# A change to a kernel

A Trainium2 kernel in raw Bass. Each change is traced through the code before it is run; then its result is given, and at the end why.

## The inputs

From the reference program:

~~~python
kernel_name = 'mk_seq_postln_d1_jaxref_r8_4d3ddc'
~~~

The reference program's inputs, by name, type and shape:

~~~text
L0_attn_x: float32 [16, 512, 128]
L0_attn_Wq: float32 [128, 128]
L0_attn_Wk: float32 [128, 128]
L0_attn_Wv: float32 [128, 128]
L0_attn_Wo: float32 [128, 128]
L0_attn_bo: float32 [128]
L0_ffn_gamma: float32 [128]
L0_ffn_beta: float32 [128]
L0_ffn_Wg: float32 [8, 128]
L0_ffn_W1: float32 [8, 128, 512]
L0_ffn_b1: float32 [8, 512]
L0_ffn_W2: float32 [8, 512, 128]
L0_ffn_b2: float32 [8, 128]
~~~

## The kernel

This version passes the check below. Parts that the changes do not touch are left out, as marked.

~~~python
from contextlib import ExitStack
import math
import concourse.bass as bass
from concourse import mybir
F32 = mybir.dt.float32
F32R = mybir.dt.float32r
BF16 = mybir.dt.bfloat16
I32 = mybir.dt.int32
ALU = mybir.AluOpType
ACT = mybir.ActivationFunctionType
AX = mybir.AxisListType
P = 128
# ... lines 13 to 17 left out
class At:
    def __init__(self, value, parity, loop):
        self.value, self.parity, self.loop = value, parity % 2, loop
    def plus(self, k):
        return At(self.value + k, self.parity + k, self.loop)
    def exists(self, n):
        return self.loop or 0 <= self.value < n
# ... lines 25 to 28 left out
def need(eng, sem, per, b, n, passed=None):
# ... lines 30 to 34 left out
def build_program(nc, x, wq, wk, wv, wo, bo, gamma, beta, wg, w1, b1, w2, b2, out):
    NB, S, D = x.shape
    E, _, F = w1.shape
    NH = D // HD
    QB = S // P
    FC = F // P
    T = NB * S
    TOPK = 2
    FIRST = (0, NB - 5, NB)
# ... lines 44 to 46 left out
    TILES = [n * TOPK // P + E - 1 for n in SEG]
    TILE0 = [0, TILES[0]]
# ... lines 49 to 51 left out
    GH = 4
    UNITS = 3 * NH // 2
    AUNITS = 3 * NH // 2
    ROUTE = 18
    LATE = 2
    RING = 12
    WEIGHTS = 6
    assert (S, D, NH, QB, FC, E) == (512, 128, 16, 4, 4, 8) and NB % 2 == 0
    x_rows = x.rearrange("b s d -> (b s) d")
    out_rows = out.rearrange("b s d -> (b s) d")
    rows_d = nc.dram_tensor("rows_d", (BASE[1] + E * REG[1] + E * P, ROW), F32, kind="Internal").ap()
    y_d = nc.dram_tensor("y_d", (T * TOPK, D), F32, kind="Internal").ap()
    qk_d = nc.dram_tensor("qk_d", (2, 2, NH // 2, 2 * HD, 8, S), BF16, kind="Internal").ap()
# ... lines 65 to 67 left out
    with ExitStack() as ctx:
        def sb(name, shape, dt=F32):
# ... lines 70 to 73 left out
        def sem(name):
            if name not in sems:
                sems[name] = ctx.enter_context(nc.semaphore(name))
            return sems[name]
        kside = sb("kside", [P, 2, NH // 2, S], BF16)
# ... lines 79 to 93 left out
        x2 = sb("x2", [P, QB, D])
        xc = sb("xc", [P, QB, D])
# ... lines 96 to 103 left out
        ident = sb("ident", [P, P])
# ... lines 105 to 133 left out
        gates = sb("gates", [P, NB * QB, TOPK])
        dest_i = sb("dest_i", [P, QB, TOPK], I32)
        dest = sb("dest", [P, QB, TOPK])
        w1_s = sb("w1_s", [P, E, F])
        w2_s = qarea[:, 0:16].rearrange("p r n -> p (r n)").bitcast(F32).rearrange("p (e c d) -> p e c d", e=E, c=FC)
        w1_t = sb("w1_t", [P, 2, F])
        b1_s = sb("b1_s", [P, E, FC])
        b1_r = sb("b1_r", [E * FC, P])
        b2_b = xin[:, 0:2].rearrange("p a q d -> p (a q) d")
        xs = sb("xs", [P, RING, ROW])
# ... lines 144 to 150 stand in the diff
        cnt = sb("cnt", [1, 2, 6, E])
        cnt_i = sb("cnt_i", [1, 2, 3, E], I32)
        flat = probs[:, :, :].rearrange("p r n -> p (r n)")
        fill = [t[:, :, :].rearrange("p q d -> p (q d)").bitcast(BF16).rearrange("p (r n) -> p r n", r=2)
                for t in (x2, xc)]
        past_i = sb("past_i", [P, 2, 2 * QB], I32)
        past_f = sb("past_f", [P, 2, 2 * QB])
        y_t = flat[:, 0:8 * S].rearrange("p (r n) -> p r n", r=4)
        x2_t = flat[:, 8 * S:12 * S].rearrange("p (r n) -> p r n", r=4)
        z_t, o_t = (flat[:, 4 * S * k:4 * S * (k + 1)].rearrange("p (r q d) -> p r q d", r=4, q=QB) for k in (3, 4))
        zst = sb("zst", [P, 4, QB, 6])
        zmv = sb("zmv", [P, 4, QB, 2])
        zrs = sb("zrs", [P, 4, 6, QB])
        ring = pb("ring", [P, 3, 2, 512])
        ps_s = ring[:, 0]
# ... lines 166 to 188 left out
        IN_TURN = [MISC[h] for h in sorted(MISC)]
        HALF = P // 2
# ... lines 191 to 194 left out
        def freed(stage):
            return sem("freed_" + stage)
        def iterations(eng, body, first=-1):
            for i in range(first, NB + 3):
# ... lines 199 to 204 stand in the diff
        def expert_steps(i, h):
            if i.loop or i.value < NB or (i.value == NB and h < 5):
# ... lines 207 to 213 stand in the diff
        def copied(n):
            if n < TILE0[1]:
                return sem("xst_ready"), n + 1
            return sem("xst_late"), n + 1 - TILE0[1]
        def last_stage(n, part):
            return LAST_AT.index(n - part) if n - part in LAST_AT else None
        def times(r, n):
            return (n - r + RING - 1) // RING
# ... lines 222 to 231 left out
        def load_heads(queue, t, w, done):
            for k in range(2):
                for p2 in range(2):
                    n = (8 * k + 4 * p2) * HD
                    of = w[:, 64 * k:64 * k + 64].rearrange("r (j p d) -> r p j d", j=GH, p=2)[:, p2]
                    queue.dma_start(t[:, n:n + GH * HD].rearrange("r (j d) -> r j d", j=GH), of).then_inc(
# ... lines 238 to 242 left out
        def store_side(sp, b, what, part):
# ... lines 244 to 251 left out
            of = (qparts, kparts)[what][:, part]
            sp.dma_start(to, of.unsqueeze(1).broadcast_to([P, 3 - part, S])).then_inc(sem(f"{name}_stored{part}"), 16)
        def place_side(sp, b, what, k):
# ... lines 255 to 261 left out
            of = qk_d[b.parity, what].rearrange("m y k n -> (y k) m n")
            sp.dma_start(to[:, 4 * k:4 * k + 4], of[:, 4 * k:4 * k + 4]).then_inc(sem(f"{name}_placed{k}"), 16)
# ... lines 264 to 275 left out
        def body_sp(sp, i):
            nxt, prev, ahead = i.plus(1), i.plus(-1), i.plus(2)
            if nxt.exists(NB):
                need(sp, sem("scores_ready"), UNITS, i, 0, sem("sp_passed"))
# ... lines 280 to 298 left out
        def prepare_experts(sp, e):
# ... lines 300 to 304 left out
            sp.dma_start(w1_s[:, e], w1[e]).then_inc(sem("experts_in"), 16)
# ... lines 306 to 311 left out
        def store_x2(sp, b):
            if not b.exists(NB):
                return
            need(sp, sem("x2_ready"), 1, b, 1, sem("sp_passed"))
            sp.dma_start(x2_d[bass.ds(b.value, 1)].rearrange("a p n -> (a p) n"),
                         x2[:, :, :].rearrange("p q d -> p (q d)")).then_inc(sem("x2_stored"), 16)
# ... lines 318 to 332 left out
        def _(sp):
            sp.dma_start(xin[:, 0], x_rows[0:S, :].rearrange("(i p) d -> p i d", p=P)).then_inc(sem("x_in0"), 16)
# ... lines 335 to 338 left out
            sp.dma_start(wo_s[:], wo).then_inc(sem("weights_in"), 16)
            load_x(sp, At(-1, 1, False))
            first = At(0, 0, False)
# ... lines 342 to 347 left out
            for t, w in ((bo_b, bo), (gam_b, gamma), (bet_b, beta)):
                sp.dma_start(t[:], w.unsqueeze(0).broadcast_to([P, D])).then_inc(sem("weights_in"), 16)
            sp.dma_start(wgt[:, :], wg.rearrange("e d -> d e"),
                         allow_slow_non_contiguous=True).then_inc(sem("weights_in"), 16)
            sp.dma_start(b1_r[:, :], b1.rearrange("e (c p) -> (e c) p", p=P)).then_inc(sem("weights_in"), 16)
# ... lines 353 to 355 left out
            def load_experts(part):
                if part == 0:
                    sp.wait_ge(freed("wo"), NB - 2)
                    sp.dma_start(b2_b, b2.unsqueeze(0).broadcast_to([P, E, D])).then_inc(sem("experts_in"), 16)
                else:
                    sp.wait_ge(sem("experts_out"), 16 * E)
                    for side in "qk":
                        for part in range(3):
                            sp.wait_ge(sem(f"{side}_stored{part}"), 16 * NB)
# ... lines 365 to 371 stand in the diff
                k = segment(m)
                if m == TILE0[k]:
                    sp.wait_ge(sem("plan_ready"), k + 1)
                    sp.wait_ge(sem("rows_sent"), 16 * TOPK * QB * FIRST[k + 1])
                    sp.wait_ge(sem("pad_tiles"), 16 * (2 * E + E * (k + 1)))
                if m >= RING:
                    sp.wait_ge(sem(f"sent{m % RING}"), 16 * (m // RING))
                row = sp.value_load(plan_i[0:1, 0, m:m + 1], min_val=0, max_val=BASE[1] + E * REG[1] + E * P - P)
                sp.dma_start(xs[:, m % RING, :], rows_d[bass.ds(row, P), :]).then_inc(sem(f"tile_in{m % RING}"), 16)
            AHEAD = 8
            def body(i):
                if not i.loop and i.value == NB - 1:
                    load_experts(0)
# ... lines 385 to 391 stand in the diff
                        if h == 13:
                            store_x2(sp, i.plus(-2))
                        if h == 9:
                            store_attention(sp, i.plus(-1))
                        if h == 10:
                            load_attention(sp, i.plus(-1))
# ... lines 398 to 402 left out
            def load_last(b):
# ... lines 404 to 407 left out
                if b == 0:
                    sp.wait_ge(sem("x2_stored"), 16 * FIRST[1])
                if b >= 4:
                    sp.wait_ge(sem("z_done"), b - 3)
                sp.dma_start(y_t[:, b % 4], y_d[b * S * TOPK:(b + 1) * S * TOPK, :].rearrange(
                    "(p i) d -> p (i d)", p=P)).then_inc(sem(f"y_in{b % 4}"), 16)
                if not FIRST[1] <= b < FIRST[1] + 4:
                    load_x2(b)
            def load_x2(b):
                if b == FIRST[1]:
                    sp.wait_ge(sem("x2_stored"), 16 * NB)
                if b >= 4:
# ... lines 420 to 431 stand in the diff
                if b is not None:
                    store_last(b)
                b = last_stage(n, 2)
                if b is not None and (b + 4 < FIRST[1] or FIRST[1] <= b < NB - 4):
                    load_last(b + 4)
                b = last_stage(n, 3)
                if b is not None and b < FIRST[1] <= b + 4:
                    load_x2(b + 4)
                if n == NT + 1:
                    for b in range(FIRST[1], FIRST[1] + 4):
# ... lines 442 to 447 stand in the diff
            def link(ins):
                chain[0] += 1
                ins.then_inc(sem("pool_chain"), 1)
                pool.wait_ge(sem("pool_chain"), chain[0])
            pool.iota(past_i[:, 0], pattern=[[1, 2 * QB]], base=2 * P, channel_multiplier=-2).then_inc(
                sem("past_rows"), 1)
            link(pool.memset(ident[:], 0.0))
            pool.affine_select(out=ident[:], in_=ident[:], pattern=[[-1, P]], compare_op=ALU.not_equal, fill=1.0,
# ... lines 456 to 513 left out
            def body(i):
                nxt, prev, rb, late = i.plus(1), i.plus(-1), i.plus(-2), i.plus(-3)
                for h in range(NH):
                    if i.exists(NB):
                        need(pool, sem("exp_done"), UNITS, i, 3 * (h // 2) + 2 + h % 2, sem("pool_passed"))
# ... lines 519 to 533 left out
                    if nxt.exists(NB) and h == 10:
                        need(pool, ready("xT"), 1, nxt, 1, sem("pool_passed"))
                        if i.value < 0:
                            pool.wait_ge(sem("weights_in"), 16 * WEIGHTS)
                        x_of = xin[:, nxt.value % 4]
                        pool.tensor_tensor(x_of, x_of, across(bo_b[:], QB), ALU.add).then_inc(sem("xbo_ready"), 1)
                    if prev.exists(NB) and h == (15 if i.value == NB - 1 else 14):
                        need(pool, sem("x2_ready"), 1, prev, 0, sem("pool_passed"))
                        need(pool, sem("xc_ready"), 1, prev, 0, sem("pool_passed"))
# ... lines 543 to 547 left out
            def send_rows(b, n):
# ... lines 549 to 551 left out
                if n == 0:
                    need(pool, sem("rows_sent"), 16 * TOPK * QB, b, 0, sem("pool_passed"))
# ... lines 554 to 558 left out
            def send(n):
# ... lines 560 to 562 left out
                pool.indirect_dma_start(
                    y_d, bass.IndirectOffsetOnAxis(ap=xs[:, n % RING, D:D + 1].bitcast(I32), axis=0),
                    ys[:, n % RING, :], None, bounds_check=T * TOPK - 1,
                    oob_is_err=False).then_inc(sem(f"sent{n % RING}"), 16)
# ... lines 567 to 585 left out
            def make_rows(pool, b, part):
                if part == 0:
                    need(pool, sem("xc_ready"), 1, b, 1, sem("pool_passed"))
                    pool.tensor_tensor(xc[:], xc[:], across(gam_b[:], QB), ALU.mult).then_inc(sem("xn_steps"), 1)
                if part == 1:
                    need(pool, ready("nT"), 1, b.plus(-1), 0, sem("pool_passed"))
                    need(pool, sem("rows_sent"), 16 * TOPK * QB, b, -16 * TOPK * QB, sem("pool_passed"))
                    pool.tensor_copy(xn[:, b.parity, :, :, D].bitcast(I32), dest[:]).then_inc(sem("xn_steps"), 1)
                    need(pool, sem("xn_steps"), 4, b, 2, sem("pool_passed"))
                    pool.tensor_tensor(xn[:, b.parity, :, 0, 0:D], xc[:], across(bet_b[:], QB),
                                       ALU.add).then_inc(sem("xn_steps"), 1)
                    pool.tensor_scalar(dest[:], dest[:], float(TOPK * S), None, ALU.add).then_inc(sem("xn_steps"), 1)
                if part == 2:
                    need(pool, sem("xn_steps"), 4, b, 4, sem("pool_passed"))
                    pool.tensor_copy(xn[:, b.parity, :, 1, 0:D], xn[:, b.parity, :, 0, 0:D]).then_inc(
                        sem("xn_ready"), 1)
            iterations(pool, body)
            def root(b):
                pool.wait_ge(sem("zshift"), b + 1)
                if b >= 4:
# ... lines 606 to 613 stand in the diff
        @block.scalar
        def _(act):
            load_heads(act, wq_s, wq, "wq_in")
            def body(i):
                nxt, prev, rb = i.plus(1), i.plus(-1), i.plus(-2)
                for h in range(NH):
                    if h == 12 and i.exists(NB):
                        copy_u(act, i, 0)
                    for u in range(3):
                        if i.exists(NB):
                            if h % 4 == 0 and u == 0:
                                need(act, sem("pv_done"), 4, i, h // 4 - 1)
                            part = {(0, 0): 0, (0, 2): 1, (1, 1): 2}.get((h % 2, u))
                            if part is not None:
                                need(act, sem("scores_ready"), UNITS, i, 3 * (h // 2) + part + 1)
                                nc.scalar.activation(of_unit(h // 2, part),
                                                     ring[:, 2 * part % 3, :, (0, P, P)[part]:S],
                                                     ACT.Exp, scale=SCALE).then_inc(sem("exp_done"), 1)
                        if h == (1 if i.value == NB else 4) and u == 0 and prev.exists(NB):
# ... lines 633 to 647 stand in the diff
                            copy_max(act, *((i, 1), (i, 2), (i, 3), (nxt, 0))[h // 4])
                        if u == 1:
                            middle(act, h, i, nxt, prev, rb)
                            if h % 4 == 2:
                                place_max(act, *((i, 1), (i, 2), (i, 3), (nxt, 0))[h // 4])
# ... lines 653 to 655 left out
            def copy_v(act, b):
                need(act, ready("v"), 1, b, 1)
                need(act, sem("pv_done"), 4, b.plus(-1), 0)
                if not b.loop and b.value == 0:
                    act.wait_ge(sem("vpad_set"), 1)
                of = ps_m[:].rearrange("p (a g j d) -> p a g j d", a=2 * QB, g=2, j=GH)
                to = vpad[:, b.parity].rearrange("p b (k g j) c -> p (b k) g j c", k=2, g=2)
                nc.scalar.activation(to[:, :, 0, :, 0:HD], of[:, :, 0], ACT.Copy)
                nc.scalar.activation(to[:, :, 1, :, 16:16 + HD], of[:, :, 1], ACT.Copy).then_inc(freed("v"), 1)
            def normalize(b, which, q, dst, done):
                ins = nc.scalar.activation(dst[:, q, :], ysum[:, q, :], ACT.Identity,
                                           bias=rs[:, 4, which, q:q + 1], scale=rs[:, 3, which, q:q + 1])
                if q == QB - 1:
                    ins.then_inc(sem(done), 1)
            def copy_u(act, b, k):
                need(act, sem("pv_done"), 4, b, 2 * k + 2)
                need(act, ready("uT"), 2, b, k)
                nc.scalar.activation(ucp[:], ps_v[:], ACT.Copy).then_inc(sem("u_copied"), 1)
            def copy_max(act, b, g):
# ... lines 675 to 678 left out
                nc.scalar.activation(mt[:], ps_m[0:4 * GH, :], ACT.Copy).then_inc(freed("mT"), 1)
            def copy_x(act, b):
                need(act, ready("xT"), 1, b, 1)
                need(act, ready("v"), 1, b, -1)
                nc.scalar.activation(xt[:, b.parity], ps_m[:], ACT.Copy).then_inc(freed("xT"), 1)
            def first_part(act, b, what):
# ... lines 685 to 688 left out
                nc.scalar.activation((qparts, kparts)[what][:, 0], ps_m[:], ACT.Copy).then_inc(sem(name + "_high"), 1)
            def middle(act, h, i, nxt, prev, rb):
# ... lines 691 to 700 left out
                if rb.exists(NB):
                    if h == 11:
                        need(act, ready("nT"), 1, rb, 1)
                        need(act, ready("lg"), 1, rb, 0)
                        nc.scalar.activation(xnt[:], ps_m[:], ACT.Copy).then_inc(freed("nT"), 1)
                    if h == 15 and rb.exists(NB - LATE):
# ... lines 707 to 716 stand in the diff
                need(act, sem("att_stored"), 16, prev, 0)
                nc.scalar.activation(attt[:], ps_m[:], ACT.Copy).then_inc(freed("aT"), 1)
            def hidden(n):
                if n >= NT:
                    return
                if n == 0:
                    act.wait_ge(sem("b1_ready"), 1)
                    act.wait_ge(sem("pv_done"), 4 * NB)
# ... lines 725 to 730 left out
                for c in range(FC):
                    ins = nc.scalar.activation(ht[:, n % 4, c, :], ps_a[:, n % 4, c * P:(c + 1) * P],
                                               ACT.Gelu_apprx_tanh,
                                               bias=b1_s[:, bass.ds(e, 1), c:c + 1].rearrange("p a b -> p (a b)"))
                ins.then_inc(sem("ht_ready"), 1)
            iterations(act, body)
            def last_norm(b, part):
                r = b % 4
                if part == 0:
# ... lines 740 to 749 stand in the diff
                act.wait_ge(sem("h_ready"), n - 3)
                nc.scalar.activation(xst[:, n % 4, :], turn_bank(n)[:, 0:P], ACT.Copy).then_inc(sem("xst_late"), 1)
            for n in STEPS:
                hidden(n)
                if TILE0[1] <= n + 2 < NT:
                    turned(n + 2)
                if n == NT:
                    act.wait_ge(sem("route"), ROUTE * NB)
                    nc.scalar.activation(late_terms[:, :, :, 0:E], late_diff[:], ACT.Exp, bias=tiny[:, :]).then_inc(
                        sem("late_exp"), 1)
                    nc.scalar.activation(late_terms[:, :, :, E], late_best[:], ACT.Exp).then_inc(sem("late_exp"), 1)
                for part in range(2):
                    b = last_stage(n, 8 + part)
                    if b is not None:
                        last_norm(b, part)
        @block.tensor
        def _(pe):
            turn = {}
            def misc(i, name, off, place):
                b = i.plus(off)
                if not b.exists(NB):
                    return
                at = IN_TURN.index((name, off, place))
# ... lines 773 to 778 left out
                if not i.loop and i.value >= NB and (name, i.value) in (("aT", NB), ("nT", NB + 1)):
                    pe.wait_ge(sem("route"), ROUTE * (i.value - 3) + 17)
# ... lines 781 to 810 left out
            def st_uT(b, k):
                need(pe, sem("u_copied"), 2, b, k + 1)
# ... lines 813 to 820 left out
            def st_wo(b, place):
                need(pe, sem("rows16_in"), 16, b, 16)
                if not b.loop and b.value == 0:
                    pe.wait_ge(sem("weights_in"), 16 * WEIGHTS)
# ... lines 825 to 831 left out
            def spare(i, mb, h):
# ... lines 833 to 835 left out
                if not mb.exists(NB):
                    pe.wait_ge(sem("max_taken"), AUNITS * NB)
                    need(pe, sem("exp_done"), UNITS, i if i.exists(NB) else At(NB - 1, NB - 1, False),
# ... lines 839 to 846 left out
                if h == LG_STEP:
                    need(pe, freed("nT"), 1, b, 1)
                    need(pe, sem("route"), ROUTE, b.plus(-1), 17)
# ... lines 850 to 855 left out
                need(pe, sem("route"), ROUTE, b, 12)
# ... lines 857 to 867 left out
            def scores(i, m, u):
# ... lines 869 to 874 left out
                if mb.exists(NB):
                    need(pe, sem("max_taken"), AUNITS, mb, (n + 11) if n < 14 else n - 13)
                else:
                    need(pe, sem("exp_done"), UNITS, i, n - 2)
# ... lines 879 to 887 left out
            def maxima(b, n, i, h):
# ... lines 889 to 895 left out
                if n in (0, AUNITS // 2):
                    for name in "qk":
                        need(pe, sem(f"{name}_placed{2 * n // AUNITS}"), 16, b, 16)
                r = (n + 12) % 24
                sb_ = i if r else i.plus(-1)
                if sb_.exists(NB):
                    need(pe, sem("exp_done"), UNITS, sb_, r if r else UNITS)
                else:
                    need(pe, sem("max_taken"), AUNITS, b, n - 2)
# ... lines 905 to 914 left out
                for c in range(2):
                    at = HALF * (1 - c)
# ... lines 917 to 928 left out
            def values(b, g, kbs):
                if not b.exists(NB):
                    return
                if kbs[0] == 0:
# ... lines 933 to 935 left out
                    if g % 2 == 0:
                        need(pe, sem("u_copied"), 2, b, g // 2)
# ... lines 938 to 944 left out
                if kbs[-1] == 2:
                    ins.then_inc(sem("pv_done"), 1)
# ... lines 947 to 950 left out
            def body(i):
                for h in range(NH):
                    mb, mg = (i, h // 4 + 2) if h < 8 else (i.plus(1), h // 4 - 2)
                    mu = 6 * mg + 3 * (h % 4 // 2)
                    scores(i, h // 2, 2 if h % 2 else 0)
# ... lines 956 to 964 stand in the diff
                        maxima(mb, mu + 1, i, h)
                    if h % 4:
                        vb, vg = (i, h // 4 - 1) if h >= 4 else (i.plus(-1), 3)
# ... lines 968 to 988 stand in the diff
            def first_product(n):
                pe.wait_ge(*copied(n))
                pe.wait_ge(sem("w1_ready"), n + 1)
                if n >= 4:
                    pe.wait_ge(sem("ht_ready"), n - 3)
                for c in range(FC):
                    ins = pe.matmul(ps_a[:, n % 4, c * P:(c + 1) * P], w1_t[:, n % 2, c * P:(c + 1) * P],
                                    xst[:, n % 4, :], start=True, stop=True)
                ins.then_inc(sem("h_ready"), 1)
            def second_product(n):
                if n == TILE0[segment(n)]:
# ... lines 1000 to 1005 stand in the diff
                    pe.wait_ge(sem("ys_ready"), n - 1)
                for c in range(FC):
                    ins = pe.matmul(ps_s[:, n % 2, 0:D], ht[:, n % 4, c, :],
                                    w2_s[:, bass.ds(e, 1), c, :].rearrange("p a d -> p (a d)"),
                                    start=(c == 0), stop=(c == FC - 1))
                ins.then_inc(sem("y_ready"), 1)
# ... lines 1012 to 1022 left out
        def _(dve):
# ... lines 1024 to 1029 left out
            for what in range(2):
                nc.vector.tensor_scalar(past_f[:, what], past_i[:, 1], float(what), NEG if what else 1.0, ALU.is_equal,
                                        ALU.mult).then_inc(sem("past_rows"), 1)
# ... lines 1033 to 1036 left out
            def maximum(b, n, part):
                if not b.exists(NB):
                    return
                need(dve, sem("max_scores"), AUNITS, b, n + 1)
# ... lines 1041 to 1045 left out
                if n % 3 < 2 or part == 1:
                    ins.then_inc(sem("max_taken"), 1)
            def mhl_of(j):
                return mhl[:, :, :, j, :].rearrange("p q f e -> p q e f")
            def split_max(b, g, low):
                if not b.exists(NB):
                    return
                if not low:
                    need(dve, sem("max_taken"), AUNITS, b, 6 * (g + 1))
# ... lines 1055 to 1065 left out
            def divide(b, k, second):
                of = ps_m[:].rearrange("p (q a c) -> p q a c", q=QB, c=16)
                if not second:
                    need(dve, ready("uT"), 2, b, k + 1)
                    nc.vector.reciprocal(urec[:], of[:, :, :, 8]).then_inc(sem("recip"), 1)
                else:
                    need(dve, sem("recip"), 2, b, k + 1)
                    need(dve, ready("aT"), 1, b, 0)
                    nc.vector.tensor_tensor(att[:, :, :].rearrange("p q (d a) -> p q a d", d=HD)[:, :, 8 * k:8 * k + 8, :],
                                            of[:, :, :, 0:HD], along(urec[:], HD), ALU.mult).then_inc(freed("uT"), 1)
# ... lines 1076 to 1120 left out
            def late_gates():
                dve.wait_ge(sem("late_exp"), 2)
                V.tensor_reduce(late_sum[:], late_terms[:], AX.X, ALU.add).then_inc(sem("late_gates"), 1)
                of = slice((NB - LATE) * QB, NB * QB)
                dve.wait_ge(sem("late_gates"), 1)
                V.reciprocal(gates[:, of, 0], late_sum[:].rearrange("p k q -> p (k q)")).then_inc(sem("late_gates"), 1)
                dve.wait_ge(sem("late_gates"), 2)
                V.tensor_tensor(gates[:, of, 1], late_terms[:, :, :, E].rearrange("p k q -> p (k q)"), gates[:, of, 0],
                                ALU.mult).then_inc(sem("late_gates"), 1)
            def route(b, n):
                if not b.exists(NB):
                    return
                need(dve, sem("route"), ROUTE, b, n)
# ... lines 1134 to 1137 left out
                if n == 1:
                    need(dve, sem("gate_exp"), 2, At(min(b.value, NB - LATE), 0, False), 0)
                if n == 11:
                    need(dve, ready("rk"), 1, b, 0)
                if 12 <= n < 15 and not b.exists(NB - LATE):
                    keep_exponents(b.value - (NB - LATE), n - 12).then_inc(sem("route"), 1)
# ... lines 1144 to 1148 left out
                ROUTING[n](b)[-1].then_inc(sem("route"), 1)
            def rows_of(b):
                if not b.exists(NB):
                    return
                need(dve, sem("route"), ROUTE, b, 18)
                with nc.allow_low_precision(reason="row numbers, whole and under 2**24"):
                    V.tensor_reduce(slot[:, b.parity], rows2, AX.X, ALU.add).then_inc(sem("slot_ready"), 1)
            def body(i):
                nxt, prev, rb, late = i.plus(1), i.plus(-1), i.plus(-2), i.plus(-3)
                for h in range(NH):
                    mb, mg = (i, h // 4 + 2) if h < 8 else (i.plus(1), h // 4 - 2)
                    mu = 6 * mg + 3 * (h % 4 // 2)
# ... lines 1161 to 1166 stand in the diff
                            need(dve, ready("lg"), 1, rb, 1)
                            V.tensor_copy(lg[:], spare_of(rb, 2)[:, 0:QB * E].rearrange(
                                "p (q e) -> p q e", e=E)).then_inc(freed("lg"), 1)
                        if at == 13 and prev.exists(NB) and i.value == NB:
                            divide(prev, 1, False)
                            divide(prev, 1, True)
                        if at == 2 * RK_STEP + 1:
                            if not i.loop and late.value == FIRST[1]:
# ... lines 1175 to 1198 left out
                        if prev.exists(NB):
# ... lines 1200 to 1202 left out
                            if at == 24:
                                need(dve, ready("wo"), 1, prev, 1)
                                need(dve, sem("xbo_ready"), 1, prev, 1)
                                need(dve, sem("x2_ready"), 1, prev, 0)
                                V.tensor_tensor(ysum[:], ps_m[:].rearrange("p (q d) -> p q d", q=QB),
                                                xin[:, prev.value % 4], ALU.add).then_inc(freed("wo"), 1)
                            if at == 26:
                                need(dve, freed("wo"), 1, prev, 1)
                                statistics(prev)
                            if at == 27:
# ... lines 1213 to 1227 stand in the diff
                step[0] += 1
                ins.then_inc(sem("plan_steps"), 1)
                dve.wait_ge(sem("plan_steps"), step[0])
            def next_segment():
                dve.wait_ge(sem("route"), ROUTE * FIRST[1])
# ... lines 1233 to 1235 left out
            def last_segment():
                dve.wait_ge(sem("route"), ROUTE * (NB - 1) + 17)
                link(V.tensor_copy(cnt[:, 1, 5], used[0:1, :]))
                V.tensor_copy(cnt_i[:, 1, 2], cnt[:, 1, 5]).then_inc(sem("ends_ready"), 1)
            def plan_part(k, part):
                c, whole, coef, ends, ones8, end = (cnt[:, k, n] for n in range(6))
                mine = slice(TILE0[k], TILE0[k] + TILES[k])
                expert, row, past = (plan[:, n, mine] for n in range(3))
                number = tile_f[0:1, mine]
                if part == 0:
                    V.memset(ones8, 1.0)
                    link(V.tensor_tensor(c, end, first_row[0:1, k], ALU.subtract))
                    link(V.tensor_scalar(c, c, float(P - 1), None, ALU.add))
                    link(V.tensor_copy(cnt_i[:, k, 0], c))
                    link(V.tensor_scalar(cnt_i[:, k, 1], cnt_i[:, k, 0], 7, None, ALU.arith_shift_right))
                    link(V.tensor_copy(whole, cnt_i[:, k, 1]))
                    V.tensor_scalar(coef, whole, -float(P), float(REG[k]), ALU.mult, ALU.add)
                    link(V.tensor_tensor_scan(ends, ones8, whole, 0.0, ALU.mult, ALU.add))
                    V.memset(expert, 0.0)
                    link(V.tensor_scalar(row, number, float(P), float(BASE[k]), ALU.mult, ALU.add))
                elif part <= E:
                    e = part - 1
                    V.tensor_scalar(past, number, ends[:, e:e + 1], coef[:, e:e + 1], ALU.is_ge, ALU.mult)
                    link(V.scalar_tensor_tensor(out=expert, in0=number, scalar=ends[:, e:e + 1], in1=expert,
                                                op0=ALU.is_ge, op1=ALU.add))
                    link(V.tensor_tensor(row, row, past, ALU.add))
                else:
# ... lines 1263 to 1279 stand in the diff
                return dve.value_load(plan_i[0:1, 1, n:n + 1], min_val=0, max_val=E - 1)
            experts = {}
            def weights(n):
                e = experts[n]
                if n >= 2:
                    dve.wait_ge(sem("h_ready"), n - 1)
                V.tensor_copy(w1_t[:, n % 2, :],
                              w1_s[:, bass.ds(e, 1), :].rearrange("p a f -> p (a f)")).then_inc(sem("w1_ready"), 1)
            def turned(n):
                dve.wait_ge(sem("tile_turned"), n + 1)
                if n >= 4:
                    dve.wait_ge(sem("h_ready"), n - 3)
                V.tensor_copy(xst[:, n % 4, :], turn_bank(n)[:, 0:P]).then_inc(sem("xst_ready"), 1)
            def result(n):
                e = experts.pop(n)
                dve.wait_ge(sem("y_ready"), n + 1)
                if n >= RING:
                    dve.wait_ge(sem(f"sent{n % RING}"), 16 * (n // RING))
                V.tensor_tensor(ys[:, n % RING, :], ps_s[:, n % 2, 0:D],
                                b2_b[:, bass.ds(e, 1), :].rearrange("p a d -> p (a d)"),
                                ALU.add).then_inc(sem("ys_ready"), 1)
            def tile(n):
                if n + 1 < NT:
                    weights(n + 1)
                if n + 2 < NT:
                    experts[n + 2] = expert_of(n + 2)
                    if n + 2 < TILE0[1]:
                        turned(n + 2)
                if 0 < n <= NT:
# ... lines 1309 to 1320 stand in the diff
                    dve.wait_ge(sem("z_half"), b + 1)
                yt = y_t[:, r].rearrange("p (q k d) -> p q k d", q=QB, k=TOPK)
                xt2 = x2_t[:, r].rearrange("p (q d) -> p q d", q=QB)
                ins = V.scalar_tensor_tensor(out=z_t[:, r, q, :], in0=yt[:, q, k, :],
                                             scalar=gates[:, b * QB + q, k:k + 1],
                                             in1=z_t[:, r, q, :] if k else xt2[:, q, :],
                                             op0=ALU.mult, op1=ALU.add)
                if q == QB - 1:
                    ins.then_inc(sem("z_done" if k else "z_half"), 1)
# ... lines 1330 to 1340 left out
            def shift(b):
                dve.wait_ge(sem("zvar"), b + 1)
                V.tensor_scalar(zrs[:, b % 4, 0, :], zmv[:, b % 4, :, 1], EPS, None, ALU.add).then_inc(
                    sem("zshift"), 1)
            def factor(b, k):
                v, s, u, t, f, m = (zrs[:, b % 4, j, :] for j in range(6))
                if k:
                    dve.wait_ge(sem("zrstd"), 5 * b + k)
                else:
                    dve.wait_ge(sem("zroot"), b + 1)
                if k == 0:
                    ins = V.tensor_tensor(u, s, s, ALU.mult)
                elif k == 1:
                    ins = V.tensor_tensor(f, u, v, ALU.mult)
                elif k == 2:
                    ins = V.tensor_scalar(f, f, -0.5, 1.5, ALU.mult, ALU.add)
                elif k == 3:
                    ins = V.tensor_tensor(t, s, f, ALU.mult)
                else:
# ... lines 1360 to 1365 stand in the diff
                    shift(b)
                b = last_stage(n, 6)
                if b is not None and q < 3:
                    factor(b, q)
# ... lines 1370 to 1375 stand in the diff
                if n == NT + 2:
                    late_gates()
                b = last_stage(n, 3)
                if b is not None:
# ... lines 1380 to 1402 left out
~~~

## The check

Each version is built for the chip and then run in the instruction-level simulator with its race detector on. The run must end, and the outputs must be finite and agree with the reference within bounds. A version can fail by a data race, a semaphore race, a deadlock, NaN or inf, wrong values, a read of memory that it has not written, or a refusal by the build. The simulator fills memory that was never written with NaN and refuses most reads of bytes that still belong to an earlier tile. The race detector takes semaphore waits and drains, with what follows from them, as order. Queue order serves between TensorE's matmuls and transposes, except in the row-tile case below; on another engine it does not order a compute instruction's write after an earlier compute instruction's read, whatever the distance. It also counts as data races, when nothing orders them, two engines on one PSUM bank and 32-partition quadrant, reads included; two matmuls from different row tiles of one tiling mode into one bank and quadrant; and two Pool instructions in which different Q7 cores both read or both write the same 16 partitions, the cores being counted from each operand's start partition. A wait on an engine's compute instruction covers its earlier compute instructions. Most reads of SBUF or PSUM bytes last written under another tensor's name are refused, padding included.

## Change 1, to the kernel above

~~~diff
--- before.py
+++ after.py
@@ -144,7 +144,7 @@
         values_of = [vpad[:, k].rearrange("p b h c -> p (b h c)") for k in range(2)]
         ht = values_of[0].rearrange("p (r c n) -> p r c n", r=4, c=FC)
         ys = values_of[1][:, 0:RING * D].rearrange("p (r d) -> p r d", r=RING)
-        xst = values_of[1][:, RING * D:RING * D + 4 * P].rearrange("p (r n) -> p r n", r=4)
+        xst = kside[:, 0].rearrange("p m n -> p (m n)").bitcast(F32)[:, 0:4 * P].rearrange("p (r n) -> p r n", r=4)
         zrow = sb("zrow", [P, ROW])
         plan = sb("plan", [1, 3, NT])
         plan_i = sb("plan_i", [1, 2, NT], I32)
@@ -199,6 +199,8 @@
                 body(At(i, i, False))
         ONE_BANK = 2 * PAIRS + 2
         def turn_bank(n):
+            if n < 2:
+                return ps_s[:, n]
             return ps_m if n > ONE_BANK and n % 2 else ps_v
         def segment(n):
             return 0 if n < TILE0[1] else 1
@@ -207,7 +209,7 @@
                 return ()
             n = 2 * ((i.value - NB) * NH + h - 5)
             return (n, n + 1)
-        LAST0, LAST_PARTS = TILE0[1] + 4, 12
+        LAST0, LAST_PARTS = TILE0[1] + 5, 12
         LAST_AT = [LAST0 + 4 * b if b < FIRST[1] else NT + 5 + 3 * (b - FIRST[1]) for b in range(NB)]
         STEPS = range(2 * PAIRS, LAST_AT[-1] + LAST_PARTS)
         assert LAST_AT == sorted(set(LAST_AT))
@@ -365,7 +367,10 @@
                     for e in range(E):
                         sp.wait_ge(sem("scores_ready"), UNITS * (NB - 1) + E + 5 + e)
                         sp.dma_start(w2_s[:, e], w2_d[e].rearrange("(c p) d -> p c d", p=P)).then_inc(
-                            sem("experts_in"), 16)
+                            sem("w2_in"), 16)
+                        if e == 2:
+                            for m in range(3):
+                                load_tile(m)
             def load_tile(m):
                 if m >= NT:
                     return
@@ -385,7 +390,7 @@
                 body_sp(sp, i)
                 if not i.loop and i.value == NB - 1:
                     load_experts(1)
-                    for m in range(AHEAD):
+                    for m in range(3, AHEAD):
                         load_tile(m)
                 if not i.loop and i.value >= NB:
                     for h in range(NH):
@@ -420,12 +425,16 @@
                     sp.wait_ge(sem("z_done"), b - 3)
                 sp.dma_start(x2_t[:, b % 4], x2_d[b]).then_inc(sem(f"y_in{b % 4}"), 16)
             def store_last(b):
+                of = out_rows[b * S:(b + 1) * S, :].rearrange("(i p) d -> p i d", p=P)
+                if b == NB - 1:
+                    sp.wait_ge(sem("o_half"), 1)
+                    sp.dma_start(of[:, QB // 2:], o_t[:, b % 4, QB // 2:]).then_inc(sem("half_stored"), 16)
+                    of = of[:, 0:QB // 2]
                 sp.wait_ge(sem("o_ready"), b + 1)
-                sp.dma_start(out_rows[b * S:(b + 1) * S, :].rearrange("(i p) d -> p i d", p=P),
-                             o_t[:, b % 4]).then_inc(sem(f"stored{b % 4}"), 16)
+                sp.dma_start(of, o_t[:, b % 4, 0:of.shape[1]]).then_inc(sem(f"stored{b % 4}"), 16)
             for n in STEPS:
                 load_tile(n + AHEAD)
-                if n == LAST0 - 2:
+                if n == LAST0 - 3:
                     for b in range(4):
                         load_last(b)
                 b = last_stage(n, 11)
@@ -442,6 +451,7 @@
                         load_last(b)
             for r in range(4):
                 sp.wait_ge(sem(f"stored{r}"), 16 * (NB // 4))
+            sp.wait_ge(sem("half_stored"), 16)
         @block.gpsimd
         def _(pool):
             chain = [0]
@@ -606,8 +616,25 @@
                     pool.wait_ge(sem("zrstd"), 5 * (b - 3))
                 v, s = (zrs[:, b % 4, k, :] for k in range(2))
                 pool.tensor_tensor(s, v, halfneg[:], ALU.pow).then_inc(sem("zroot"), 1)
+            def add_first(b):
+                r = b % 4
+                if b == FIRST[1]:
+                    pool.wait_ge(sem("route"), ROUTE * NB)
+                if b == NB - LATE:
+                    pool.wait_ge(sem("late_gates"), 3)
+                pool.wait_ge(sem(f"y_in{r}"), 32 * (b // 4 + 1))
+                pool.wait_ge(sem("o_ready"), b - 3)
+                for q in range(QB):
+                    ins = pool.scalar_tensor_tensor(
+                        out=z_t[:, r, q, :], in0=y_t[:, r].rearrange("p (q k d) -> p q k d", q=QB, k=TOPK)[:, q, 0, :],
+                        scalar=gates[:, b * QB + q, 0:1], in1=x2_t[:, r].rearrange("p (q d) -> p q d", q=QB)[:, q, :],
+                        op0=ALU.mult, op1=ALU.add)
+                ins.then_inc(sem("z_half"), 1)
             for n in STEPS:
                 send(n - 1)
+                b = last_stage(n, 0)
+                if b is not None and b >= FIRST[1]:
+                    add_first(b)
                 b = last_stage(n, 4)
                 if b is not None:
                     root(b)
@@ -633,15 +660,16 @@
                             copy_u(act, prev, 1)
                         if h == 5 and u == 0 and nxt.exists(NB):
                             copy_v(act, nxt)
-                        if u != 1 and h in (1, 5, 9, 11) and rb.exists(NB):
-                            if h == 1 and u == 0:
+                        first, second = (6, 7) if i.value == NB else (1, 5)
+                        if u != 1 and h in (first, second, 9, 11) and rb.exists(NB):
+                            if h == first and u == 0:
                                 need(act, sem("rstd"), 8, rb, 8)
                                 need(act, sem("xn_ready"), 1, rb, 0)
                             if h == 9 and u == 0:
                                 need(act, sem("x2_stored"), 16, rb, 0)
-                            second = h < 9
-                            normalize(rb, int(second), 2 * (h in (5, 11)) + u // 2, xc if second else x2,
-                                      "xc_ready" if second else "x2_ready")
+                            again = h < 9
+                            normalize(rb, int(again), 2 * (h in (second, 11)) + u // 2, xc if again else x2,
+                                      "xc_ready" if again else "x2_ready")
                         if u == 2 and h == 8 and prev.exists(NB):
                             copy_attention(act, prev)
                         if u == 2 and h % 4 == 1:
@@ -707,10 +735,10 @@
                         need(act, sem("route"), ROUTE, rb, 2)
                         nc.scalar.activation(terms[:, :, 0:E], rt[:, 1], ACT.Exp, bias=tiny[:, :]).then_inc(
                             sem("gate_exp"), 1)
-                if h == 3 and i.plus(-3).exists(NB - LATE):
+                if h == (0 if i.value == NB else 3) and i.plus(-3).exists(NB - LATE):
                     need(act, sem("route"), ROUTE, i.plus(-3), 7)
                     nc.scalar.activation(terms[:, :, E], rv[:, 3], ACT.Exp).then_inc(sem("gate_exp"), 1)
-                if h == 3 and i.value == NB:
+                if h == 0 and i.value == NB:
                     nc.scalar.activation(warm[:, :], tiny[:, :], ACT.Gelu_apprx_tanh)
             def copy_attention(act, prev):
                 need(act, ready("aT"), 1, prev, 1)
@@ -740,10 +768,12 @@
                     act.wait_ge(sem("zrstd"), 5 * (b + 1))
                     if b >= 4:
                         act.wait_ge(sem(f"stored{r}"), 16 * (b // 4))
+                if b == NB - 1 and part == 1:
+                    return
                 for q in (2 * part, 2 * part + 1):
                     ins = nc.scalar.activation(o_t[:, r, q, :], z_t[:, r, q, :], ACT.Identity,
                                                bias=zrs[:, r, 5, q:q + 1], scale=zrs[:, r, 3, q:q + 1])
-                if part == 1:
+                if part == 1 or b == NB - 1:
                     ins.then_inc(sem("o_ready"), 1)
             def turned(n):
                 act.wait_ge(sem("tile_turned"), n + 1)
@@ -956,9 +986,9 @@
                     maxima(mb, mu + (2 if h % 2 else 0), i, h)
                     if h in MISC:
                         misc(i, *MISC[h])
+                    if i.value == NB and h in (0, 2):
+                        first_tiles(h // 2)
                     for n in expert_steps(i, h)[:1]:
-                        if n == 0:
-                            first_tiles()
                         tile(n)
                     if h % 2 == 0:
                         scores(i, h // 2, 1)
@@ -968,21 +998,21 @@
                         values(vb, vg, ((0,), (1,), (3, 2))[h % 4 - 1])
                     for n in expert_steps(i, h)[1:]:
                         tile(n)
-            def first_tiles():
-                pe.wait_ge(sem("weights_in"), 16 * WEIGHTS)
-                pe.wait_ge(sem("max_taken"), AUNITS * NB)
-                pe.wait_ge(sem("exp_done"), UNITS * NB)
-                pe.wait_ge(sem("u_copied"), 2 * NB)
-                turn_tile(0)
-                pe.wait_ge(sem("experts_in"), 16 * (2 * E + 1))
-                pe.transpose(ps_s[:, 1, 3 * P:3 * P + E * FC], b1_r[:, :], ident[0:E * FC, 0:E * FC]).then_inc(
-                    sem("b1_turned"), 1)
-                turn_tile(1)
+            def first_tiles(n):
+                if n == 0:
+                    pe.wait_ge(sem("weights_in"), 16 * WEIGHTS)
+                    pe.wait_ge(sem("max_taken"), AUNITS * NB)
+                    pe.wait_ge(sem("exp_done"), UNITS * NB)
+                    pe.transpose(ps_s[:, 1, 3 * P:3 * P + E * FC], b1_r[:, :], ident[0:E * FC, 0:E * FC]).then_inc(
+                        sem("b1_turned"), 1)
+                turn_tile(n)
             def turn_tile(n):
                 pe.wait_ge(sem(f"tile_in{n % RING}"), 16 * (n // RING + 1))
                 if n == ONE_BANK + 1:
                     pe.wait_ge(sem("route"), ROUTE * (NB - 1) + 17)
-                if n >= 1:
+                if n == 2:
+                    pe.wait_ge(sem("u_copied"), 2 * NB)
+                if n >= 3:
                     pe.wait_ge(*copied(n - 1 if n <= ONE_BANK else n - 2))
                 pe.transpose(turn_bank(n)[:, 0:P], xs[:, n % RING, 0:D], ident[:]).then_inc(
                     sem("tile_turned"), 1)
@@ -1000,6 +1030,8 @@
                     pe.wait_ge(sem("plan_ready"), segment(n) + 1)
                 e = pe.value_load(plan_i[0:1, 1, n:n + 1], min_val=0, max_val=E - 1)
                 pe.wait_ge(sem("ht_ready"), n + 1)
+                if n == 0:
+                    pe.wait_ge(sem("w2_in"), 16 * E)
                 if n == 1:
                     pe.wait_ge(sem("b1_ready"), 1)
                 if n >= 2:
@@ -1161,6 +1193,8 @@
                     gb, gg = ((i, 1), (i, 2), (i, 3), (nxt, 0))[h // 4]
                     for half in range(2):
                         at = 2 * h + half
+                        if i.value == NB and at in (0, 1, 5):
+                            first_tiles(at)
                         if at in (2 * LG_STEP + 1, 2 * RK_STEP + 1) and mb.exists(NB):
                             need(dve, sem("max_scores"), AUNITS, mb, mu + 2)
                         if at == 2 * LG_STEP + 1 and rb.exists(NB):
@@ -1213,15 +1247,15 @@
                                 aggregate(prev)
                         if i.exists(NB) and at in (30, 31):
                             divide(i, 0, at == 31)
-                        if not i.loop and i.value == NB - 1 and 18 <= at < 20 + E:
-                            plan_part(0, at - 18)
-                        if not i.loop and i.value == NB + 2 and (at in range(14, 32, 2) or at == 31):
+                        if i.value == NB - 1 and 16 <= at <= 17 + E // 2:
+                            for part in (0,) if at == 16 else (2 * at - 33, 2 * at - 32)[:1 + (at < 17 + E // 2)]:
+                                plan_part(0, part)
+                        if i.value == NB + 2:
                             if at == 14:
                                 last_segment()
-                            plan_part(1, (at - 13) // 2)
+                            if at == 15 or at in range(16, 32, 2) or at == 31:
+                                plan_part(1, at // 2 - 7 + (at == 31))
                         for n in expert_steps(i, h)[half:half + 1]:
-                            if n == 0:
-                                first_tiles()
                             tile(n)
             step = [0]
             def link(ins):
@@ -1263,17 +1297,19 @@
                     link(V.tensor_scalar(expert, expert, float(E - 1), None, ALU.min))
                     V.tensor_copy(plan_i[:, 0, mine], row)
                     V.tensor_copy(plan_i[:, 1, mine], expert).then_inc(sem("plan_ready"), 1)
-            def first_tiles():
-                dve.wait_ge(sem("experts_in"), 16 * (2 * E + 1))
-                for n in (0, 1):
-                    experts[n] = expert_of(n)
-                weights(0)
-                dve.wait_ge(sem("pv_done"), 4 * NB)
-                turned(0)
-                dve.wait_ge(sem("b1_turned"), 1)
-                V.tensor_copy(b1_s[:].rearrange("p e c -> p (e c)"), ps_s[:, 1, 3 * P:3 * P + E * FC]).then_inc(
-                    sem("b1_ready"), 1)
-                turned(1)
+            def first_tiles(at):
+                if at == 0:
+                    dve.wait_ge(sem("experts_in"), 16 * (E + 1))
+                    for n in (0, 1):
+                        experts[n] = expert_of(n)
+                    weights(0)
+                elif at == 1:
+                    dve.wait_ge(sem("b1_turned"), 1)
+                    V.tensor_copy(b1_s[:].rearrange("p e c -> p (e c)"), ps_s[:, 1, 3 * P:3 * P + E * FC]).then_inc(
+                        sem("b1_ready"), 1)
+                    turned(0)
+                else:
+                    turned(1)
             def expert_of(n):
                 if n == TILE0[segment(n)]:
                     dve.wait_ge(sem("plan_ready"), segment(n) + 1)
@@ -1309,12 +1345,12 @@
                     result(n - 1)
             def add_choice(b, k, q):
                 r = b % 4
+                if k == 0 and b >= FIRST[1]:
+                    return
                 if k == 0 and q == 0:
                     dve.wait_ge(sem(f"y_in{r}"), 32 * (b // 4 + 1))
                     if b == 0:
                         dve.wait_ge(sem("route"), ROUTE * NB)
-                    if b == NB - LATE:
-                        dve.wait_ge(sem("late_gates"), 3)
                     if b >= 4:
                         dve.wait_ge(sem("o_ready"), b - 3)
                 if k == 1 and q == 0:
@@ -1360,6 +1396,14 @@
                     ins = V.scalar_tensor_tensor(out=m, in0=zmv[:, b % 4, :, 0], scalar=-1.0, in1=t, op0=ALU.mult,
                                                  op1=ALU.mult)
                 ins.then_inc(sem("zrstd"), 1)
+            def other_half(b):
+                r = b % 4
+                dve.wait_ge(sem("zrstd"), 5 * (b + 1))
+                dve.wait_ge(sem(f"stored{r}"), 16 * (b // 4))
+                for q in range(QB // 2, QB):
+                    ins = V.tensor_scalar(o_t[:, r, q, :], z_t[:, r, q, :], zrs[:, r, 3, q:q + 1],
+                                          zrs[:, r, 5, q:q + 1], ALU.mult, ALU.add)
+                ins.then_inc(sem("o_half"), 1)
             def factors(n, q):
                 b = last_stage(n, 3)
                 if b is not None and q == 1:
@@ -1370,6 +1414,8 @@
                 b = last_stage(n, 7)
                 if b is not None and q in (1, 2):
                     factor(b, q + 2)
+                if b == NB - 1 and q == QB - 1:
+                    other_half(b)
             iterations(dve, body)
             for n in STEPS:
                 tile(n)
~~~

### Trace

1. Hunks in order.
- `xst` moves from `values_of[1]` to an F32 view of `kside[:, 0]`.
- `turn_bank(n)` gives `ps_s[:, n]` for n < 2; `LAST0` grows by 1.
- SP: `w2_s` loads count on the new `w2_in`; tiles 0 to 2 load inside `load_experts(1)`.
- `store_last` splits batch NB-1 (`o_half`, `half_stored`); the first `load_last` group is issued at `LAST0 - 3`.
- Pool: new `add_first`, writing `z_t` and counting `z_half`.
- Act: at iteration NB the second normalize moves to h 6 and 7, the late exponent and the Gelu warm-up to h 0; `last_norm` leaves half of NB-1 to DVE.
- PE: `first_tiles` splits over h 0 and h 2 of iteration NB; the waits in `turn_tile` and `second_product` change.
- DVE: `first_tiles` splits over at 0, 1 and 5; plan parts are rescheduled; `add_choice` skips k 0 for late batches; new `other_half`.

2. `xst` size and lifetime. `kside[:, 0]` is 8 × 512 BF16, that is 8192 bytes per partition; the view takes 512 floats, 2048 bytes, so it fits without new space. NB is even, so the last batch has parity 1 and `kside[:, 0]` last serves NB-2. Does `turned(0)` overwrite a key still being read? It waits `tile_turned` >= 1, from a PE transpose issued after all those score products, and a wait covers earlier PE instructions. The tensor name remains `kside`, and each tile's 128 columns are written before `first_product` reads them. Closed.

3. `ht` and `ys` remain in `vpad`. DVE loses its `pv_done` wait. `hidden(0)` still waits `pv_done` 4*NB before writing `ht`; `result(0)` waits `y_ready`, whose product waited `ht_ready`. So `ys` is also written after the last values product. Closed.

4. SP order. At e = 2 the threshold is UNITS*(NB-1)+15, then `load_tile(0)` waits `plan_ready` 1. DVE runs plan part 0 at 16, parts 1 and 2 at 17, 3 and 4 at 18, 5 and 6 at 19, 7 and 8 at 20, and 9 at 21, all in iteration NB-1. Nothing printed makes those plan parts wait on the remaining `w2_s` loads. No cycle is visible. Tiles 3 to 7 follow, so each tile is loaded once.

5. Expert weights. `experts_in` now receives 8 increments of 16 from `w1_s` and one from `b2_b`: 16*(E+1), which is the new DVE wait. The eight `w2_s` DMAs reach 16*E on `w2_in`, awaited at `second_product(0)`. `b1_r` is under `weights_in`, awaited before its transpose. Closed by these counts.

6. PE and DVE on `ps_s` at iteration NB. `ps_s = ring[:, 0]`, ring being [P, 3, 2, 512] F32, so `ps_s[:, 0]` and `ps_s[:, 1]` are one 2 KiB bank each.
PE at h 0: waits `weights_in`, `max_taken`, `exp_done`; transposes `b1_r` into `ps_s[:, 1, 384:416]`, increments `b1_turned`; then `turn_tile(0)` into `ps_s[:, 0, 0:128]`.
DVE at 1: waits `b1_turned` >= 1, reads `ps_s[:, 1, 384:416]`, increments `b1_ready`, then `turned(0)` reads bank 0.
PE at h 2: `turn_tile(1)` writes `ps_s[:, 1, 0:128]`, the bank DVE reads for `b1_s`.

7. What holds `turn_tile(1)` behind the DVE read? Its lines for n = 1: `pe.wait_ge(sem("tile_in1"), 16)`, a DMA count; `n == ONE_BANK + 1` is not shown to equal 1, and would give only a `route` count; `n == 2` is false; `n >= 3` is false. The removed form had `if n >= 1: pe.wait_ge(*copied(n - 1 ...))`, which for n = 1 waited `xst_ready` 1, and it put tile 1 in `ps_v`. On PE the `b1_ready` wait stands only in `second_product(1)`, later in PE order.

8. Could something between h 0 and h 2 on PE give the order? `scores` and `maxima` serve batch NB, which does not exist. `values(NB-1, 3, ...)` runs at h 1; its printed DVE-free wait `u_copied` is for even g, and g is 3. `misc` returns when its batch is absent. Work of NB-1 and NB-2 in `misc` is consumed later: `divide(prev, 1)` at 13, `copy_attention` at h 8, `nT` on Act at h 11. The printed special `aT` wait belongs to that later work. The exact `MISC` entries and the bodies of `values` and `spare` are left out; no printed line supplies a wait on a DVE instruction from at 1 onward.

9. Does the disjoint column range help? The PSUM page of the Trainium skill says that a TensorE write and a VectorE read in one bank and quadrant collide even at disjoint columns. Both accesses span all four quadrants: the b1 transpose yields [128, 32], the tile transpose [128, 128]. The check counts that pair as a data race unless a wait orders it. The values products between them lend time, not order.

10. The remaining uses of these banks. `second_product(0)` overwrites `ps_s[:, 0]` after `first_product(0)` waited `xst_ready` 1. `second_product(1)` waits `b1_ready`, after `xst_ready` 2. Tile 2 enters `ps_v` after `u_copied` 2*NB; tile 3 waits `copied(2)`. Those close; only tile 1 against b1 stays open.

11. `z_half` has two incrementers. For b < NB-5 DVE counts, from NB-5 Pool does. Can Pool's count come early? The y load for NB-5 is issued at NT+1, and the late tiles' sends depend on DVE results; DVE's earlier choices precede the last results for moderate NB. The hidden wait before that load is not printed, so this is likely ordered rather than proved. Pool's operands are SBUF only, and gates are covered by `route` and `late_gates`.

12. Tail. `other_half` runs at stage 7, q 3, after the factors at q 1 and 2, and waits `zrstd` 5*NB and the slot's store. Act gives `o_ready` for NB-1 after part 0. SP stores halves on `o_half` and `o_ready`, and the final waits cover both. Second-segment plan parts: at 15 part 0, 16 to 30 parts 1 to 8, 31 part 9, all in order. Closed.

13. Weighing: the b1 read by DVE and the tile 1 transpose by PE share one PSUM bank in every partition, with no ordering wait in the printed code. It is met early in iteration NB, ahead of the uncertain `z_half` question at the tail. A left-out `misc` wait is the only escape. The forecast is a PSUM-bank data race.

Verdict before the run: it fails with a data race (chance of passing: 27 in 100).

### Result

The version was refused by the build.

~~~text
ValueError: I-5645: Engine Pool is invalid for TensorScalarPtr instruction. Must be DVE. A scalar_tensor_tensor runs only on the Vector engine (DVE), and the compiler refuses the program. Use nc.vector.scalar_tensor_tensor
  line 1447, in kernel: build_program(nc, *args, out)
  line 455, in build_program: @block.gpsimd
  line 637, in _: add_first(b)
  line 628, in add_first: ins = pool.scalar_tensor_tensor(
~~~

## Trying a fix

The message says that a `scalar_tensor_tensor` runs only on DVE, while the kernel calls it on Pool. The call is `pool.scalar_tensor_tensor` in the new `add_first(b)`, which change 1 gave Pool for batches from `FIRST[1]`; no other printed Pool line makes that call. Per q it computes `y_t * gates + x2_t`. The repair must keep the work on Pool, so it can use two `tensor_tensor` instructions, as Pool already runs elsewhere: a multiply with the gate column broadcast over D, then an add of `x2_t`, here with a semaphore wait between them because the second reads what the first writes. Moving it to DVE would undo the change. Steps 6 to 9 also leave `turn_tile(1)` and the DVE read of `b1_turned` data unordered on one PSUM bank; a `b1_ready` wait at n == 1 supplies that order.

~~~diff
--- before.py
+++ after.py
@@ -625,10 +625,10 @@
                 pool.wait_ge(sem(f"y_in{r}"), 32 * (b // 4 + 1))
                 pool.wait_ge(sem("o_ready"), b - 3)
-                for q in range(QB):
-                    ins = pool.scalar_tensor_tensor(
-                        out=z_t[:, r, q, :], in0=y_t[:, r].rearrange("p (q k d) -> p q k d", q=QB, k=TOPK)[:, q, 0, :],
-                        scalar=gates[:, b * QB + q, 0:1], in1=x2_t[:, r].rearrange("p (q d) -> p q d", q=QB)[:, q, :],
-                        op0=ALU.mult, op1=ALU.add)
-                ins.then_inc(sem("z_half"), 1)
+                gate = gates[:, b * QB:(b + 1) * QB, 0].unsqueeze(2).broadcast_to([P, QB, D])
+                yt = y_t[:, r].rearrange("p (q k d) -> p q k d", q=QB, k=TOPK)
+                pool.tensor_tensor(z_t[:, r], yt[:, :, 0, :], gate, ALU.mult).then_inc(sem("z_first"), 1)
+                pool.wait_ge(sem("z_first"), b - FIRST[1] + 1)
+                pool.tensor_tensor(z_t[:, r], z_t[:, r], x2_t[:, r].rearrange("p (q d) -> p q d", q=QB),
+                                   ALU.add).then_inc(sem("z_half"), 1)
             for n in STEPS:
                 send(n - 1)
@@ -1011,4 +1011,6 @@
                 if n == ONE_BANK + 1:
                     pe.wait_ge(sem("route"), ROUTE * (NB - 1) + 17)
+                if n == 1:
+                    pe.wait_ge(sem("b1_ready"), 1)
                 if n == 2:
                     pe.wait_ge(sem("u_copied"), 2 * NB)
~~~

Pool now issues only `tensor_tensor`, all operands start at partition 0 in SBUF, and `z_first` counts one product per late batch before its sum. The `b1_ready` wait cannot close a cycle in printed code: DVE needs only `b1_turned`, the plan and earlier loads for it. The risks are the left-out bodies: the early `gate_exp` wait, the SP loads inside `load_experts(1)` and `z_half` with two incrementers. A pass is somewhat more likely than not. Chance of passing: 60 in 100.

The patched version passed the check.

The run confirms that the build accepts the patched version and the check finds no fault; it did not run on a chip. The patch cures the opcode fault. "The repair must keep the work on Pool" is too strong: `normalize` shows the Scalar engine taking a per-partition `scale`, so the product could go there. Moving the product and sum to DVE would take back only this part of change 1, not the whole change. "Pool now issues only `tensor_tensor`" holds only for `add_first`: other Pool lines still issue `tensor_scalar`, `tensor_copy` and the indirect DMA. The fused operation becomes two with a wait. The `b1_ready` wait was not tested alone, and the need for it rests partly on PE lines that are left out.

## Why change 1 failed

The rule comes from the build message: the engine named on the instruction is enough for a refusal. Operand memory, counts and ordering play no part. In the starting kernel the product and sum for late batches ran in `add_choice` as `V.scalar_tensor_tensor` with k = 0, on the engine that accepts it.

On a chip. The build refuses this version, so no program exists and nothing reaches a chip.

The trace in hindsight. Step 11 went wrong. It closed the new Pool instruction with "Pool's operands are SBUF only", which tests the memory and assumes that the opcode is legal on Pool. The printed code gave the warning: every other printed `scalar_tensor_tensor` is issued through `V`, while Pool's printed arithmetic uses `tensor_tensor`, `tensor_scalar` and `tensor_copy`.

Step 13 ranked the bank conflict first because it comes early in iteration NB; a refused build precedes any iteration. Its "only escape", a left-out `misc` wait, is also too narrow: step 8 had named the left-out bodies of `values` and `spare` as well.

The second fault, in steps 6 to 9, is what the printed lines suggest, but no run showed it, and a wait in the left-out PE lines between h 0 and h 2 could rule it out. The patched version cannot meet it: `turn_tile(1)` waits for `b1_ready`, so the tile transpose follows the read of `ps_s[:, 1, 384:416]`. Its pass does not prove that the race was there before.

To carry over. When a change moves an instruction to another engine, check that the engine accepts that instruction at all, before checking its operands, waits and banks. A fused operation that the kernel issues only on the Vector engine is a reason to look up its legality on Pool.
